# A change to a kernel

A Trainium2 kernel in raw Bass. Each change is traced through the code before it is run; then its result is given, and at the end why.

## The inputs

From the reference program:

~~~python
kernel_name = 'mk_decoder_preln_d1_seqx_r8_5ca915'
~~~

The reference program's inputs, by name, type and shape:

~~~text
x: float32 [8, 256, 128]
ctx_1024: float32 [8, 256, 128]
L0_attn_latent_queries: float32 [1, 64, 16, 8]
L0_attn_W_k: float32 [128, 128]
L0_attn_W_v: float32 [128, 128]
L0_attn_W_g: float32 [1024, 128]
L0_attn_W_p: float32 [128, 128]
L0_xattn_igate_kernel: float32 [384, 4]
L0_xattn_igate_bias: float32 [4]
L0_xattn_fgate_kernel: float32 [384, 4]
L0_xattn_fgate_bias: float32 [4]
L0_xattn_rms_scale: float32 [32]
L0_ffn_gate_w: float32 [8, 128]
L0_ffn_we_gate: float32 [8, 128, 128]
L0_ffn_we_up: float32 [8, 128, 128]
L0_ffn_we_down: float32 [8, 128, 128]
L0_ffn_ws_gate: float32 [256, 128]
L0_ffn_ws_up: float32 [256, 128]
L0_ffn_ws_down: float32 [128, 256]
~~~

## The kernel

This version passes the check below. Parts that the changes do not touch are left out, as marked.

~~~python
from contextlib import ExitStack
import numpy as np
import concourse.bass as bass
from concourse import mybir
ALU = mybir.AluOpType
ACT = mybir.ActivationFunctionType
AX_X = mybir.AxisListType.X
F32 = mybir.dt.float32
BF16 = mybir.dt.bfloat16
U32 = mybir.dt.uint32
F32R = mybir.dt.float32r
B, T, C = 8, 256, 128
P = 128
TT = T // P
NT = B * TT
H, L, D = 16, 64, 8
HP = H // 2
NH, HD = 4, 32
BH = B * NH
E, I = 8, 128
NSH = 2
CAP = 640
BLK = 4
NB = NT // BLK
WV = 2 * D + 1
VCOLS = HP * TT * WV
LN_EPS = 1e-5
RMS_EPS = 1e-6
ATTN_DVE_STEPS = 15
MIX_DVE_STEPS = 8
NEG = -1.0e30
WARM = 16
def constants():
# ... lines 34 to 39 left out
    return {
# ... lines 41 to 43 left out
        "latent_mask": np.tile(latent, (1, 8)).astype(np.float32),
        "causal_mask": np.where(i[:, None] <= i[None, :], 0.0, NEG).astype(np.float32),
        "before": (i[:, None] < i[None, :]).astype(np.float32),
        "expert_ids": np.tile(np.repeat(np.arange(E), NT)[None, :], (P, 1)).astype(np.float32),
    }
class Chain:
    def __init__(self, eng, sem):
        self.eng, self.sem, self.total, self.base, self.k = eng, sem, 0, 0, 0
    def loop(self, t, per):
        self.total += self.k
        self.base, self.per, self.k = self.total + t * per, per, 0
    def end(self, n):
        assert self.k == self.per, f"steps in the loop: {self.k}"
        self.total += n * self.per
        self.base, self.k = self.total, 0
    def count(self, ins):
        self.k += 1
        ins.then_inc(self.sem, 1)
    def wait(self):
        self.eng.wait_ge(self.sem, self.base + self.k)
    def step(self, ins):
        self.count(ins)
        self.wait()
def decoder_layer(nc, a, out):
    scale = 1.0 / float(np.sqrt(D))
    qk_scale = 1.0 / float(np.sqrt(HD))
    with ExitStack() as ctx:
        def sb(name, shape, dt=F32):
            return ctx.enter_context(nc.sbuf_tensor(name, shape, dt))
        def pb(name, shape):
            return ctx.enter_context(nc.psum_tensor(name, shape, F32))
        def sem(name):
            return ctx.enter_context(nc.semaphore(name))
# ... lines 77 to 96 left out
        before, before_b = sb("before_s", [P, P]), sb("before_b", [P, P], BF16)
# ... lines 98 to 106 left out
        ve1, ve2, ve3 = (sb(f"ve{i}", [P, TT]) for i in (1, 2, 3))
        rs1, rs2, rs3 = (sb(f"rs{i}", [P, TT]) for i in (1, 2, 3))
        nb1, nb2, nb3 = (sb(f"nb{i}", [P, TT]) for i in (1, 2, 3))
        xn1, xn2, xn3 = (sb(f"xn{i}", [P, TT, C]) for i in (1, 2, 3))
        xnT, xkT = sb("xnT", [C, T]), sb("xkT", [C, P])
        xn_hi, xn_lo = sb("xn_hi", [C, T], F32R), sb("xn_lo", [C, T], F32R)
# ... lines 113 to 151 left out
        ps3, ps4 = pb("ps3", [P, 512]), pb("ps4", [P, 512])
# ... lines 153 to 164 left out
        var1_v, var2_v, var3_v = sem("var1_v"), sem("var2_v"), sem("var3_v")
        rs1_p, rs2_p, rs3_p = sem("rs1_p"), sem("rs2_p"), sem("rs3_p")
        xn1_a, xn2_a, xn3_a = sem("xn1_a"), sem("xn2_a"), sem("xn3_a")
        kT_v, v_a, gsub_v, ssub_v, at_v, lat_v, wn_v, x1_v = (sem(n) for n in ("kT_v", "v_a", "gsub_v", "ssub_v", "at_v", "lat_v", "wn_v", "x1_v"))
        kkv_v, gt_mm, gT_a, gates_mm, gr_a, flog_a, m_v, em_a, emT_mm, emT_a, cs_v, gi_p, giT_mm, giT_a, neg_v, dif_p = (
            sem(n) for n in ("kkv_v", "gt_mm", "gT_a", "gates_mm", "gr_a", "flog_a", "m_v", "em_a", "emT_mm", "emT_a", "cs_v", "gi_p", "giT_mm", "giT_a", "neg_v", "dif_p"))
        d_mm, qk_mm, d_a, c_v, pv_mm, hs_a, ht_mm = (sem(n) for n in ("d_mm", "qk_mm", "d_a", "c_v", "pv_mm", "hs_a", "ht_mm"))
        var4_v, y_v, y2_p, x2_p, x3_mm, x3_a = (
            sem(n) for n in ("var4_v", "y_v", "y2_p", "x2_p", "x3_mm", "x3_a"))
# ... lines 174 to 192 left out
        GROUPS = (range(0, B - 2), range(B - 2, B))
# ... lines 194 to 217 left out
        def _(pool):
# ... lines 219 to 235 left out
            def scale_bias(var_ready, b, mv, ve, rs, nb, applied, done):
                pool.wait_ge(var_ready, b + 1)
                if isinstance(b, int) and b > 0:
                    pool.wait_ge(applied, b)
                own.count(pool.tensor_tensor(nb, mv[:, :, 0], minus[:], ALU.mult))
                own.step(pool.tensor_tensor(ve, mv[:, :, 1], ln_eps[:], ALU.add))
                own.step(pool.tensor_tensor(rs, ve, mhalf[:, 0:TT], ALU.pow))
                pool.tensor_tensor(nb, nb, rs, ALU.mult).then_inc(done, 1)
            mh4 = mhalf[:].rearrange("p (n h) -> p n h", n=TT)
            def low_part(b):
                pool.wait_ge(xnT_a, b + 1)
                pool.tensor_tensor(xn_lo[:], xnT[:], xn_hi[:].bitcast(F32), ALU.subtract).then_inc(xnlo_p, 1)
            def attn_step(t, front=True, nxt=True, tail=True):
                if front:
                    low_part(t + 1)
                if nxt:
                    scale_bias(var1_v, t + 2, mv1, ve1[:], rs1[:], nb1[:], xn1_a, rs1_p)
                if tail:
                    scale_bias(var2_v, t - 1, mv2, ve2[:], rs2[:], nb2[:], xn2_a, rs2_p)
            scale_bias(var1_v, 0, mv1, ve1[:], rs1[:], nb1[:], xn1_a, rs1_p)
            low_part(0)
# ... lines 257 to 269 left out
            def key_rows(i):
                pool.wait_ge(cs_v, i + 1)
                if i:
                    pool.wait_ge(giT_mm, i)
                pool.tensor_tensor(gi[:], gr[i][0:BH, :], cs[:], ALU.subtract).then_inc(gi_p, 1)
                pool.wait_ge(gi_p, i + 1)
                own.step(pool.tensor_tensor(dif[:], gi[:, P:T], gi[:, 0:P], ALU.subtract))
                own.step(pool.tensor_copy(dif_b[:], dif[:]))
                own.count(pool.tensor_copy(dif3[i][0:BH, :], dif_b[:]))
                own.step(pool.tensor_tensor(dif_r[:], dif[:], dif_b[:], ALU.subtract))
            def key_low(i):
                own.step(pool.tensor_copy(dif_b[:], dif_r[:]))
                own.step(pool.tensor_copy(dif3[i][BH:2 * BH, :], dif_b[:]))
                pool.tensor_tensor(dif3[i][2 * BH:3 * BH, :], dif_r[:], dif_b[:], ALU.subtract).then_inc(dif_p, 1)
                pool.wait_ge(dif_p, i + 1)
# ... lines 285 to 288 left out
            def mix_step(t):
                b = t - 2
                if 0 <= b < B:
                    pool.wait_ge(var4_v, b + 1)
                    own.step(pool.tensor_tensor(ve4[:], v4[:], rms_eps[:], ALU.add))
                    own.step(pool.tensor_tensor(rs4[:], ve4[:], mh4, ALU.pow))
                    pool.wait_ge(y_v, b + 1)
                    pool.tensor_tensor(y2.rearrange("p n (h d) -> p (n h) d", h=NH), y1[:].rearrange("p n (h d) -> p (n h) d", h=NH),
                                       rs4[:].rearrange("p n h -> p (n h)").unsqueeze(2).to_broadcast([P, TT * NH, HD]),
                                       ALU.mult).then_inc(y2_p, 1)
                    pool.wait_ge(y2_p, b + 1)
                    pool.tensor_tensor(x[:, tiles(b), :], x[:, tiles(b), :], y2, ALU.add).then_inc(x2_p, 1)
                if 0 <= t - 3 < B:
                    scale_bias(var3_v, t - 3, mv3[(t - 3) % 2], ve3[:], rs3[:], nb3[:], xn3_a, rs3_p)
            for t in range(B + 3):
                mix_step(t)
# ... lines 305 to 308 left out
            def sum_experts(k, first, experts=E):
                for e in range(1, experts):
                    pool.wait_ge(yw_v, k * E + e + 1)
                    if e > 1:
                        pool.wait_ge(acc_p, k * (E - 1) + e - 1)
                    elif not first:
                        pool.wait_ge(fin_v, k)
                    pool.tensor_tensor(acc[:], acc[:] if e > 1 else yw[0][:], yw[e % 2][:], ALU.add).then_inc(acc_p, 1)
# ... lines 317 to 321 left out
        def _(act):
# ... lines 323 to 327 left out
            def copy_gates(b):
                act.wait_ge(gt_mm, b + 1)
                if isinstance(b, int) and b >= GROUPS[1][0]:
                    act.wait_ge(gates_mm, 1)
                act.copy(gT[:].rearrange("p n (g b h) -> p (n g) b h", g=2, b=B)[:, :, bass.ds(b, 1), :],
                         gates_ps.rearrange("p (a o h) -> p a o h", o=1, h=NH)).then_inc(gT_a, 1)
            def gate_rows(i):
                act.wait_ge(gates_mm, i + 1)
                act.wait_ge(rows_ld, 16 * len(rows_loads))
                act.activation(gr[i][:], group_rows, ACT.Identity, bias=gate_bias[:]).then_inc(gr_a, 1)
            def log_parts(i):
                f = slice(BH, 2 * BH)
                act.wait_ge(gr_a, i + 1)
                own.step(act.activation(f_abs[f, :], gr[i][f, :], ACT.Abs))
                own.step(act.activation(f_exp[f, :], f_abs[f, :], ACT.Exp, scale=-1.0))
                act.activation(f_log[f, :], f_exp[f, :], ACT.Ln, bias=1.0).then_inc(flog_a, 1)
            def exp_m(i):
                act.wait_ge(m_v, i + 1)
                if i:
                    act.wait_ge(emT_mm, i)
                act.activation(em[:], m_row[:], ACT.Exp, scale=-1.0).then_inc(em_a, 1)
            def exp_gates(b, n, first):
                act.wait_ge(gsub_v, 2 * b + n + 1)
                if not first:
                    act.wait_ge(et_mm, 2 * b + n - 1)
                act.activation(g_exp[:, n, :], g_sub[:, n, :], ACT.Exp, scale=scale).then_inc(ge_a, 1)
            def copy_xnT(b):
                act.wait_ge(xn_mm, b + 1)
                act.copy(xkT[:].rearrange("c (n t) -> c n t", n=TT), ps3[:, 0:T].rearrange("c (n t) -> c n t", n=TT)[:, :, 0:L])
                act.copy(xn_hi[:], ps3[:, 0:T])
                act.copy(xnT[:], ps3[:, 0:T]).then_inc(xnT_a, 1)
            def normalise(t, rs, nb, xn, ready, done):
                act.wait_ge(ready, t + 1)
                for n in range(TT):
                    ins = act.activation(xn[:, n, :], x[:, t * TT + n, :], ACT.Identity, bias=nb[:, n:n + 1], scale=rs[:, n:n + 1])
                ins.then_inc(done, 1)
            normalise(0, rs1, nb1, xn1, rs1_p, xn1_a)
            copy_xnT(0)
            act.wait_ge(zero_p, 1)
            def copy_qT(b):
                act.wait_ge(q_mm, b + 1)
                act.copy(qT[:, toks(b)], ps3[:, T:2 * T]).then_inc(qT_a, 1)
            def step(t, front=True, nxt=True, tail=True, q=True):
                if front:
                    act.wait_ge(kT_v, t + 1)
                    if tail:
                        act.wait_ge(at_mm, t)
                    vps = ps3[:, 2 * P:3 * P].rearrange("q (p j) -> q p j", p=HP)
                    va = vaug[:, 0:HP * TT * WV].rearrange("q (p n j) -> q p n j", p=HP, n=TT)
                    act.copy(va[0:64, :, 0, 0:2 * D], vps[0:64])
                    act.copy(va[64:128, :, 1, 0:2 * D], vps[64:128]).then_inc(v_a, 1)
                if q:
                    normalise(t - 2, rs2, nb2, xn2, rs2_p, xn2_a)
                if nxt:
                    normalise(t + 1, rs1, nb1, xn1, rs1_p, xn1_a)
                if front and not tail:
                    exp_gates(t, 0, True)
                if front:
                    act.wait_ge(ssub_v, t + 1)
                    if tail:
                        act.wait_ge(pt_mm, t)
                    act.activation(prob[:], s_sub[:], ACT.Exp, scale=scale).then_inc(p_a, 1)
                if tail:
                    act.wait_ge(wt_mm, t)
                    act.copy(wu[:].rearrange("p g t -> p (g t)"), ps4[:]).then_inc(wu_a, 1)
                if q:
                    copy_qT(t - 2)
                if front and tail:
                    exp_gates(t, 0, False)
                if q:
                    copy_gates(t - 2)
                def copy_pT():
                    act.wait_ge(pt_mm, t + 1)
                    if tail:
                        act.wait_ge(at_mm, t)
                    act.copy(pT[:], ps1[:]).then_inc(pT_a, 1)
                def copy_eT(n, ps):
                    act.wait_ge(et_mm, 2 * t + n + 1)
                    act.copy(eT[:, :, n * P:(n + 1) * P], ps[:].rearrange("p (h t) -> p h t", h=HP)).then_inc(eT_a, 1)
                gates_first = not tail
                if nxt:
                    act.wait_ge(g_mm, 2 * t + 2)
                    copy_xnT(t + 1)
                elif front:
                    copy_pT()
                    gate_rows(0)
                    log_parts(0)
                    exp_gates(t, 1, False)
                if front:
                    if tail:
                        act.wait_ge(wt_mm, t)
                    if gates_first:
                        copy_eT(0, ps0)
                    if nxt:
                        copy_pT()
                    if not gates_first:
                        copy_eT(0, ps0)
                if tail:
                    act.wait_ge(wn_mm, t)
                    act.copy(wnT[:], ps4[:, 0:T]).then_inc(wnT_a, 1)
                if front:
                    if nxt:
                        exp_gates(t, 1, not tail)
                    copy_eT(1, ps2)
            step(0, tail=False, q=False)
            step(1, q=False)
            with act.Fori(2, B - 1) as t:
                step(t)
            step(B - 1, nxt=False)
            def copy_xT(b):
                act.wait_ge(x3_mm, b + 1)
                act.copy(xT[:, toks(b)], ps3[:, 0:T])
                act.copy(x_hi[:, toks(b)], ps3[:, 0:T]).then_inc(x3_a, 1)
            def copy_q_last(b):
                act.wait_ge(q_mm, b + 1)
                act.copy(qT[:, toks(b)], ps3[:, T:2 * T]).then_inc(qT_a, 1)
            def decays(b, h):
                act.wait_ge(d_mm, NH * b + h + 1)
                if b:
                    act.wait_ge(c_v, NH * (b - 1) + h + 1)
                act.wait_ge(giT_a, group_of(b) + 1)
                act.activation(decay[:, h, :], halves(ps0, h)[:, 0:T + P], ACT.Exp, bias=giT[:, NH * b + h:NH * b + h + 1]).then_inc(d_a, 1)
            group_cols = lambda i: slice(NH * GROUPS[i][0], NH * GROUPS[i][-1] + NH)
            def copy_gi(i):
                act.wait_ge(giT_mm, i + 1)
                act.copy(giT[:, group_cols(i)], ps3[:, 2 * T - BH:2 * T][:, group_cols(i)]).then_inc(giT_a, 1)
            def copy_em(i):
                act.wait_ge(emT_mm, i + 1)
                act.copy(emT[:, :, group_cols(i)],
                         ps3[:, T:T + TT * BH].rearrange("p (n r) -> p n r", n=TT)[:, :, group_cols(i)]).then_inc(emT_a, 1)
            def evacuate(b):
                act.wait_ge(pv_mm, b + 1)
                if b:
                    act.wait_ge(ht_mm, b)
                act.activation(hs[:], ps3[:, 0:T], ACT.Identity, scale=rms_c[:])
                act.activation(sqT, ps3[:, 0:T], ACT.Square)
                act.copy(ss, ps3[:, T:2 * T]).then_inc(hs_a, 1)
            def mix_step(t, after=None):
                if 1 <= t <= 2:
                    copy_gates(B - 3 + t)
                if t < B:
                    decays(t, 2)
                    decays(t, 3)
                if t == 2:
                    gate_rows(1)
                if t >= 4:
                    normalise(t - 4, rs3, nb3, xn3, rs3_p, xn3_a)
                if 1 <= t <= B:
                    evacuate(t - 1)
                if t == 2:
                    log_parts(1)
                if t + 1 < B:
                    decays(t + 1, 0)
                    decays(t + 1, 1)
                if after:
                    after()
                if t == 1:
                    copy_q_last(B - 1)
                if t == 4:
                    exp_m(1)
                if t >= 4:
                    copy_xT(t - 4)
                if t == 4:
                    copy_gi(1)
                    copy_em(1)
            exp_m(0)
            copy_gi(0)
            decays(0, 0)
            decays(0, 1)
            act.wait_ge(wt_mm, B)
            act.copy(wu[:].rearrange("p g t -> p (g t)"), ps4[:]).then_inc(wu_a, 1)
            decays(0, 2)
            decays(0, 3)
            normalise(B - 2, rs2, nb2, xn2, rs2_p, xn2_a)
            act.wait_ge(wn_mm, B)
            act.copy(wnT[:], ps4[:, 0:T]).then_inc(wnT_a, 1)
            copy_em(0)
            decays(1, 0)
            decays(1, 1)
            copy_q_last(B - 2)
            normalise(B - 1, rs2, nb2, xn2, rs2_p, xn2_a)
            def silu(n, par):
                act.wait_ge(gu_mm, n + 1)
                if not (isinstance(n, int) and n < 2):
                    act.wait_ge(hh_v, n - 1)
                act.activation(si[par][:], halves(ps0, par), ACT.Silu).then_inc(si_a, 1)
            for t in range(1, B - 1):
                mix_step(t)
            mix_step(B - 1, after=lambda: silu(0, 0))
            mix_step(B, after=lambda: silu(1, 1))
            normalise(B - 3, rs3, nb3, xn3, rs3_p, xn3_a)
            silu(2, 0)
            copy_xT(B - 3)
            silu(3, 1)
            silu(4, 0)
            normalise(B - 2, rs3, nb3, xn3, rs3_p, xn3_a)
            copy_xT(B - 2)
            normalise(B - 1, rs3, nb3, xn3, rs3_p, xn3_a)
            silu(5, 1)
            copy_xT(B - 1)
            act.wait_ge(lsub_v, 1)
            act.activation(lexp, lsub, ACT.Exp).then_inc(lexp_a, 1)
            for n in range(6, NSH * NB):
                silu(n, n % 2)
            with act.Fori(0, NB) as k:
                for e in range(E):
                    silu(routed(k, e), e % 2)
        @block.vector
        def _(dve):
            own = Chain(dve, dve_own)
            tt = dve.tensor_tensor
            def stats(b, bn):
                for n in range(TT):
                    own.count(dve.bn_stats(bn[:, n, :], x[:, b * TT + n, :]))
            def moments(bn, mv, done):
                for n in range(TT):
                    ins = dve.bn_aggr(mv[:, n, :], bn[:, n, :])
                    if n < TT - 1:
                        own.count(ins)
                ins.then_inc(done, 1)
            dve.wait_ge(x0_ld, 16)
            stats(0, bn1)
            own.wait()
            moments(bn1, mv1, var1_v)
            for j in range(2):
                half = slice(512 * j, 512 * j + 512)
                if j == 0:
                    dve.wait_ge(wg_ld, 16)
                dve.tensor_copy(wg_hi[:, half], wg[:, half]).then_inc(wghi_v, 1)
            for j in range(2):
                half = slice(512 * j, 512 * j + 512)
                dve.wait_ge(wghi_v, j + 1)
                tt(wg_lo[:, half], wg[:, half], wg_hi[:, half].bitcast(F32), ALU.subtract).then_inc(wglo_v, 1)
            dve.wait_ge(ident_ld, 16)
            own.step(dve.tensor_copy(ident_b[:], ident[:]))
            eye = ident[:].rearrange("p (h l) -> p h l", h=2)
            own.step(tt(rep_b[:].rearrange("p (h l) -> p h l", h=2), eye[:, 0:1, :].to_broadcast([P, 2, L]),
                        eye[:, 1:2, :].to_broadcast([P, 2, L]), ALU.add))
            dve.wait_ge(mask_ld, 16 * len(mask_loads))
            own.step(dve.tensor_copy(latent_mask_b[:], latent_mask[:]))
            own.step(dve.tensor_copy(causal_b[:], causal[:]))
            own.step(dve.tensor_copy(before_b[:], before[:]))
            dve.tensor_copy(pick_h[:], ident[:].rearrange("p (h d) -> p h d", h=NH)[:, :, 0]).then_inc(const_v, 1)
            dve.tensor_reduce(ones_h[:], ident[:].rearrange("p (h d) -> p h d", h=NH), AX_X, ALU.add).then_inc(const_v, 1)
            for part in range(3):
                dve.tensor_copy(pick[BH * part:BH * part + BH], ident[0:BH, 0:BH]).then_inc(const_v, 1)
            def subtract_max(ps, n_groups, mx, dst, ready, count, used, used_count, done):
                dve.wait_ge(ready, count)
                if used is not None:
                    dve.wait_ge(used, used_count)
                v = ps[:].rearrange("p (g l) -> p g l", g=n_groups)
                own.step(dve.tensor_reduce(mx, v, AX_X, ALU.max))
                tt(dst.rearrange("p (g l) -> p g l", g=n_groups), v, mx.unsqueeze(2).to_broadcast([P, n_groups, L]),
                   ALU.subtract).then_inc(done, 1)
            def keys(b, nxt=True):
                if nxt:
                    stats(b + 1, bn1)
                dve.wait_ge(kv_mm, b + 1)
                if not (isinstance(b, int) and b == 0):
                    dve.wait_ge(s_mm, b)
                own.step(tt(k1[:], ps3[:, 0:P], cos[:], ALU.mult))
                own.step(tt(k2[:], ps3[:, P:2 * P], sin[:], ALU.mult))
                tt(kT[:], k1[:], k2[:], ALU.add).then_inc(kT_v, 1)
                if nxt:
                    moments(bn1, mv1, var1_v)
            def weights(t):
                dve.wait_ge(wtr_mm, t)
                w = ps4[:].rearrange("p (g j) -> p g j", j=32)
                own.step(dve.reciprocal(w_rden[:].rearrange("p (g h) -> p g h", h=2), w[:, :, 2 * D:2 * D + 2]))
                tt(wn[:].rearrange("p n (g h d) -> p (n g) h d", h=2, d=D),
                   w[:, :, 0:2 * D].rearrange("p g (h d) -> p g h d", h=2),
                   w_rden[:].rearrange("p (g h) -> p g h", h=2).unsqueeze(3).to_broadcast([P, TT * HP, 2, D]),
                   ALU.mult).then_inc(wn_v, 1)
            def attn_residual(t):
                dve.wait_ge(pr_mm, t)
                tt(x[:, tiles(t - 1), :], x[:, tiles(t - 1), :], ps4[:, 0:T].rearrange("p (n c) -> p n c", n=TT),
                   ALU.add).then_inc(x1_v, 1)
                dve.wait_ge(x1_v, t)
            def step(t, front=True, nxt=2, tail=True, between=None):
                first = not tail
                if front:
                    if first:
                        subtract_max(ps0, H, g_max[:, 0, :], g_sub[:, 0, :], g_mm, 2 * t + 1,
                                     None if first else ge_a, 2 * t - 1, gsub_v)
                    subtract_max(ps1, 16, s_max[:], s_sub[:], s_mm, t + 1, None if first else p_a, t, ssub_v)
                    if not first:
                        subtract_max(ps0, H, g_max[:, 0, :], g_sub[:, 0, :], g_mm, 2 * t + 1,
                                     None if first else ge_a, 2 * t - 1, gsub_v)
                if tail:
                    weights(t)
                if front:
                    subtract_max(ps2, H, g_max[:, 1, :], g_sub[:, 1, :], g_mm, 2 * t + 2,
                                 None if first else ge_a, 2 * t, gsub_v)
                if between:
                    between()
                if nxt:
                    keys(t + 1, nxt=nxt == 2)
                if front:
                    dve.wait_ge(at_mm, t + 1)
                    av = ps1[:].rearrange("q (p w) -> q p w", p=HP)
                    den = av[:, :, 0:TT * WV].rearrange("q p (n j) -> q p n j", n=TT)[:, :, :, 2 * D]
                    own.step(dve.reciprocal(a_rden[:], den))
                    for h2 in range(2):
                        r = slice(64 * h2, 64 * h2 + 64)
                        chunks = av[r, :, 0:TT * WV].rearrange("q p (n j) -> q p n j", n=TT)
                        ins = tt(a_n[r], chunks[:, :, :, D * h2:D * h2 + D], a_rden[r].unsqueeze(3).to_broadcast([64, HP, TT, D]), ALU.mult)
                        if h2 < 1:
                            own.count(ins)
                    ins.then_inc(at_v, 1)
                if tail:
                    attn_residual(t)
# ... lines 639 to 652 left out
            def scan_rows(i):
                dve.wait_ge(flog_a, i + 1)
                own.step(dve.scalar_tensor_tensor(out=logf[:], in0=gr[i][f, :], scalar=0.0, in1=f_log[f, :],
                                                  op0=ALU.min, op1=ALU.subtract))
                if i:
                    dve.wait_ge(gi_p, i)
                dve.tensor_tensor_scan(cs[:], logf[:], zeros[:], 0.0, ALU.add, ALU.add).then_inc(cs_v, 1)
                if i:
                    dve.wait_ge(em_a, i)
                dve.tensor_tensor_scan(m_row[:], logf[:], gr[i][0:BH, :], -3.0e38, ALU.add, ALU.max).then_inc(m_v, 1)
            def neg_rows(i):
                dve.wait_ge(m_v, i + 1)
                own.count(tt(neg[:, 0:T], cs[:], m_row[:], ALU.subtract))
                own.step(tt(neg[:, T:T + P], cs[:, P:T], m_row[:, P:T], ALU.subtract))
                own.step(dve.tensor_copy(neg3[i][0:BH, :], neg[:]))
                own.step(tt(neg_r[:], neg[:], neg3[i][0:BH, :], ALU.subtract))
            def neg_low(i):
                own.step(dve.tensor_copy(neg3[i][BH:2 * BH, :], neg_r[:]))
                tt(neg3[i][2 * BH:3 * BH, :], neg_r[:], neg3[i][BH:2 * BH, :], ALU.subtract).then_inc(neg_v, 1)
# ... lines 672 to 685 left out
            def first_rows():
                scan_rows(0)
                neg_rows(0)
                neg_low(0)
            step(B - 1, nxt=0, between=first_rows)
            def low_part(b):
                dve.wait_ge(x3_a, b + 1)
                tt(x_lo[:, toks(b)], xT[:, toks(b)], x_hi[:, toks(b)].bitcast(F32), ALU.subtract).then_inc(xlo_v, 1)
            def weigh(b, h):
                dve.wait_ge(qk_mm, b + 1)
                dve.wait_ge(d_a, NH * b + h + 1)
                if b > 1 and h == 0:
                    dve.wait_ge(pv_mm, b - 1)
                dve.scalar_tensor_tensor(out=cc[b % 2][:, h, :], in0=score_bank(h)[:, 0:T + P], scalar=qk_scale,
                                         in1=decay[:, h, :], op0=ALU.mult, op1=ALU.mult).then_inc(c_v, 1)
# ... lines 701 to 715 left out
            def mixed_moments(b):
                dve.wait_ge(x2_p, b + 1)
                stats(b, bn3)
                own.wait()
                if b > 1:
                    dve.wait_ge(rs3_p, b - 1)
                moments(bn3, mv3[b % 2], var3_v)
            def mix_step(t):
                if t < B:
                    for h in range(NH):
                        weigh(t, h)
                if t >= 5:
                    low_part(t - 5)
                if 1 <= t <= B:
                    normaliser(t - 1)
                if t >= 2:
                    mixed_moments(t - 2)
                if t == 2:
                    scan_rows(1)
                if t == 3:
                    neg_rows(1)
                if t == 4:
                    neg_low(1)
# ... lines 739 to 751 left out
            def hidden(n, slot):
                dve.wait_ge(si_a, n + 1)
                if not (isinstance(n, int) and n < 4):
                    dve.wait_ge(dn_mm, n - 3)
                tt(hh[slot], halves(ps1, slot), si[slot % 2], ALU.mult).then_inc(hh_v, 1)
            def add_shared(k):
                dve.wait_ge(dn_mm, NSH * (k + 1))
                dve.wait_ge(xn3_a, min(B, (k + 1) * BLK // TT))
                xb = x[:, k * BLK:(k + 1) * BLK, :]
                tt(xb, xb, halves(ps2, 1).rearrange("p (n c) -> p n c", n=BLK), ALU.add).then_inc(sx_v, 1)
# ... lines 762 to 815 left out
            def places():
                dve.wait_ge(cnt_mm, 1)
                flat = lambda v: v.rearrange("p e n -> p (e n)")
                own.step(dve.tensor_copy(flat(tot), ps4[:, 3 * P:4 * P]))
                own.step(dve.tensor_tensor_scan(flat(pre), flat(carry[:]), flat(tot), 0.0, ALU.mult, ALU.add))
                own.step(tt(flat(pre), flat(pre), flat(tot), ALU.subtract))
                own.step(tt(flat(pos), ps4[:, 2 * P:3 * P], flat(pre), ALU.add))
                dve.scalar_tensor_tensor(out=comb, in0=pos, scalar=float(CAP), in1=ow,
                                         op0=ALU.is_lt, op1=ALU.mult).then_inc(comb_v, 1)
                dve.wait_ge(sx_v, NB)
                dve.wait_ge(comb_v, 1)
            def weighted(k, e, first=False):
                dve.wait_ge(dn_mm, routed(k, e) + 1)
                if not first or e >= 2:
                    dve.wait_ge(acc_p, k * (E - 1) + max(e - 2, 1) if e >= 2 else k * (E - 1))
                tt(yw[e % 2], halves(ps2, e).rearrange("p (n c) -> p n c", n=BLK),
                   comb[:, e, bass.ds(k * BLK, BLK)].unsqueeze(2).to_broadcast([P, BLK, C]), ALU.mult).then_inc(yw_v, 1)
            def finish(k):
                xb = x[:, bass.ds(k * BLK, BLK), :]
                dve.wait_ge(acc_p, (k + 1) * (E - 1))
                tt(xb, xb, acc, ALU.add).then_inc(fin_v, 1)
            def experts(k, first):
                for e in range(0, E, 2):
                    if e or not first:
                        hidden(routed(k, e), e % 4)
                        hidden(routed(k, e + 1), e % 4 + 1)
# ... lines 842 to 846 left out
                    if e:
                        weighted(k, e - 2, first)
                        weighted(k, e - 1, first)
                    elif not first:
                        weighted(k - 1, E - 2)
                        weighted(k - 1, E - 1)
# ... lines 853 to 865 left out
        def _(pe):
            mm = pe.matmul
            def gates_of(b):
                pe.wait_ge(rows_ld, 16 * len(rows_loads))
                pe.wait_ge(kkv_v, 1)
                pe.wait_ge(qT_a, b + 1)
                for n in range(TT):
                    cols = bass.ds(b * T + n * P, P)
                    out_n = gates_ps[:, 2 * NH * n:2 * NH * n + 2 * NH].rearrange("p (g h) -> p g h", g=2)
                    mm(out_n, ctxT[:, cols], gate_cols(kk), start=True, stop=False)
                    ins = mm(out_n, qT[:, cols], gate_cols(kq), start=False, stop=True)
                ins.then_inc(gt_mm, 1)
            def gate_rows(i):
                pe.wait_ge(gT_a, GROUPS[i][-1] + 2)
                for n in range(TT):
                    ins = pe.transpose(ps3[0:2 * BH, n * P:n * P + P], gT[:, n, :], ident[:])
                ins.then_inc(gates_mm, 1)
            def transpose_em(i):
                pe.wait_ge(em_a, i + 1)
                for n in range(TT):
                    ins = pe.transpose(ps3[:, T + n * BH:T + (n + 1) * BH], em[:, n * P:(n + 1) * P], ident[0:BH, 0:BH])
                ins.then_inc(emT_mm, 1)
            def transpose_gi(i):
                pe.wait_ge(gi_p, i + 1)
                pe.transpose(ps3[:, 2 * T - BH:2 * T], gi[:, 0:P], ident[0:BH, 0:BH]).then_inc(giT_mm, 1)
            def transpose_xn(b):
                pe.wait_ge(xn1_a, b + 1)
                for n in range(TT):
                    ins = pe.transpose(ps3[:, n * P:(n + 1) * P], xn1[:, n, :], ident[:])
                ins.then_inc(xn_mm, 1)
# ... lines 896 to 901 left out
            def keys_values(b):
                pe.wait_ge(xnT_a, b + 1)
                mm(ps3[:, 0:P], wk[:], xkT[:], start=True, stop=True)
                mm(ps3[:, P:2 * P], wkr[:], xkT[:], start=True, stop=True)
                mm(ps3[:, 2 * P:3 * P], xkT[:], wv[:], start=True, stop=True).then_inc(kv_mm, 1)
            keys_values(0)
            pe.wait_ge(wglo_v, 2)
            def heads(t, later):
                pe.wait_ge(eT_a, 2 * t)
                pe.wait_ge(lat_v, t)
                if later:
                    pe.wait_ge(x1_v, t - 1)
                for p in range(HP):
                    r = 32 * (p % 4)
                    ins = mm(ps4[r:r + 32, T * (p // 4):T * (p // 4) + T], lat[:, p, :], eT[:, p, :],
                             start=True, stop=True)
                ins.then_inc(wt_mm, 1)
            def transpose_heads(t):
                pe.wait_ge(wu_a, t)
                for n in range(TT):
                    for g in range(2):
                        ins = pe.transpose(ps4[:, (2 * n + g) * P:(2 * n + g + 1) * P], wu[:, g, n * P:(n + 1) * P], ident[:])
                ins.then_inc(wtr_mm, 1)
            def transpose_wn(t):
                pe.wait_ge(wn_v, t)
                for n in range(TT):
                    ins = pe.transpose(ps4[:, n * P:(n + 1) * P], wn[:, n, :], ident[:])
                ins.then_inc(wn_mm, 1)
            def project(t):
                pe.wait_ge(wnT_a, t)
                for n in range(TT):
                    ins = mm(ps4[:, n * P:(n + 1) * P], wnT[:, n * P:(n + 1) * P], wp[:], start=True, stop=True)
                ins.then_inc(pr_mm, 1)
            def transpose_xn2(b):
                pe.wait_ge(xn2_a, b + 1)
                pe.wait_ge(gT_a, b + 1)
                for n in range(TT):
                    ins = pe.transpose(ps3[:, T + n * P:T + n * P + P], xn2[:, n, :], ident[:])
                ins.then_inc(q_mm, 1)
            def step(t, front=True, nxt=True, tail=True, q=True):
                first = not tail
                def gates(n, ps):
                    if not first:
                        pe.wait_ge(eT_a, 2 * t - 1 + n)
                    for j in range(2):
                        for i, (xp, wp_) in enumerate(((xn_hi, wg_hi), (xn_hi, wg_lo), (xn_lo, wg_hi))):
                            ins = mm(ps[:, 512 * j:512 * j + 512], xp[:, n * P:(n + 1) * P], wp_[:, 512 * j:512 * j + 512],
                                     start=(i == 0), stop=(i == 2))
                    ins.then_inc(g_mm, 1)
                if front and first:
                    pe.wait_ge(xnlo_p, t + 1)
                    gates(0, ps0)
                if front:
                    pe.wait_ge(kT_v, t + 1)
                    if first:
                        pe.wait_ge(const_v, 5)
                        pe.wait_ge(zero_p, 1)
                        pe.wait_ge(attn_ld, 16 * len(attn_loads))
                    if not first:
                        pe.wait_ge(at_v, t)
                    sides = [(ps1[:, 512 * i:512 * i + 512], slice(64 * i, 64 * i + 64)) for i in range(2)]
# ... lines 963 to 968 left out
                    ins.then_inc(s_mm, 1)
                if front and not first:
                    pe.wait_ge(xnlo_p, t + 1)
                    gates(0, ps0)
                if tail:
                    heads(t, q)
                if q:
                    pe.wait_ge(v_a, t + 1)
                    transpose_xn2(t - 2)
                if front:
                    gates(1, ps2)
                if tail:
                    transpose_heads(t)
                if q and not nxt:
                    gates_of(t - 2)
                if nxt:
                    if q:
                        pe.wait_ge(qT_a, t - 1)
                    else:
                        pe.wait_ge(v_a, t + 1)
                    transpose_xn(t + 1)
                if q and nxt:
                    gates_of(t - 2)
                def transpose_gates(n, ps):
                    pe.wait_ge(ge_a, 2 * t + n + 1)
                    for p in range(HP):
                        ins = pe.transpose(ps[:, p * P:(p + 1) * P], g_exp[:, n, p * P:(p + 1) * P], ident[:])
                    ins.then_inc(et_mm, 1)
                gates_first = first
                if front:
                    if gates_first:
                        transpose_gates(0, ps0)
                    pe.wait_ge(p_a, t + 1)
                    for p in range(HP):
                        ins = pe.transpose(ps1[:, p * P:(p + 1) * P], prob[:, p * P:(p + 1) * P], ident[:])
                    ins.then_inc(pt_mm, 1)
                    if not nxt:
                        gate_rows(0)
                    if not gates_first:
                        transpose_gates(0, ps0)
                if tail:
                    transpose_wn(t)
                if nxt:
                    keys_values(t + 1)
                if front:
                    pe.wait_ge(pT_a, t + 1)
                    for p in range(HP):
                        w = p * TT * WV
                        ins = mm(ps1[:, p * P:p * P + TT * WV], pT[:, p * P:(p + 1) * P], vaug[:, w:w + TT * WV], start=True, stop=True)
                    ins.then_inc(at_mm, 1)
                if tail:
                    project(t)
                if front:
                    transpose_gates(1, ps2)
            step(0, tail=False, q=False)
            step(1, q=False)
            for t in range(2, B - 1):
                step(t)
            step(B - 1, nxt=False)
            def decay_logs(b, h):
                if b or h > 1:
                    pe.wait_ge(d_a, NH * b + h - 1)
                g, r, d = group_of(b), pick[:, NH * b + h:NH * b + h + 1].to_broadcast([3 * BH, P]), halves(ps0, h)
                if b == GROUPS[g][0] and h == 0:
                    pe.wait_ge(neg_v, g + 1)
                    pe.wait_ge(dif_p, g + 1)
                mm(d[:, 0:T + P], r, neg3[g][:], start=True, stop=True)
                mm(d[:, T:T + P], dif3[g][:], r, start=False, stop=True, skip_group_check=True)
                corners = d[:, 0:T + P].rearrange("p (n t) -> p n t", t=P)[:, 0:TT + 1:TT, :]
                mm(corners, ident_b[:], causal_b[:].unsqueeze(1).to_broadcast([P, TT, P]), start=False, stop=True,
                   skip_group_check=True).then_inc(d_mm, 1)
            def scores(b):
                if b:
                    pe.wait_ge(c_v, NH * b)
                for n in range(TT):
                    for h in range(NH):
                        rows = slice(HD * h, HD * h + HD)
                        cols = slice(0, T) if n == 0 else slice(T, T + P)
                        ins = mm(score_bank(h)[:, cols], ctxT[rows, b * T + n * P:b * T + n * P + P], qT[rows, b * T + n * P:(b + 1) * T],
                                 start=(n == 0), stop=True, skip_group_check=True)
                ins.then_inc(qk_mm, 1)
            def weigh_values(b):
                pe.wait_ge(c_v, NH * (b + 1))
                if b == 0:
                    pe.wait_ge(val_ld, 16)
                    pe.wait_ge(gT_a, B)
                elif b == 1:
                    pe.wait_ge(gr_a, 2)
                elif b == 4:
                    pe.wait_ge(emT_a, 2)
                elif b > 4:
                    pe.wait_ge(x3_a, b - 3)
                for src, col in ((vall, 0), (None, T)):
                    for n in range(TT):
                        for h in range(NH):
                            rows = slice(HD * h, HD * h + HD)
                            w = ones_f[:] if src is None else src[:, b * TT + n, rows]
                            m_ = cc[b % 2][:, h, 0:T] if n == 0 else cc[b % 2][:, h, T:T + P]
                            ins = mm(ps3[rows, col + n * P:col + T], w, m_, start=(n == 0 and col == 0), stop=True, skip_group_check=True)
                ins.then_inc(pv_mm, 1)
            def transpose_mixed(b):
                pe.wait_ge(hs_a, b + 1)
                if b == 0:
                    pe.wait_ge(x1_v, B)
                else:
                    pe.wait_ge(y_v, b)
                if b >= 4:
                    pe.wait_ge(x3_a, b - 3)
                    logits(b - 4)
                for n in range(TT):
                    pe.transpose(ps4[:, n * P:(n + 1) * P], hs[:, n * P:(n + 1) * P], ident[:])
                for i, (src, sel) in enumerate(((ss, pick_h), (sqT, ones_h))):
                    for n in range(TT):
                        o = T + (i * TT + n) * NH
                        ins = mm(ps4[:, o:o + NH], src[:, n * P:(n + 1) * P], sel[:], start=True, stop=True, skip_group_check=True)
                ins.then_inc(ht_mm, 1)
            def logits(b):
                if b == 0:
                    pe.wait_ge(exp_ld, 16 * len(exp_loads))
                for n in range(b * TT, b * TT + TT):
                    ins = mm(ps4[:, 3 * P + n * E:3 * P + n * E + E], xT[:, n * P:(n + 1) * P], gate_w[:, 0:E],
                             start=True, stop=True, skip_group_check=True)
                return ins
            def transpose_xn3(b):
                pe.wait_ge(xn3_a, b + 1)
                pe.wait_ge(hs_a, min(B, b + 4))
                if b:
                    pe.wait_ge(x3_a, b)
                for n in range(TT):
                    ins = pe.transpose(ps3[:, n * P:(n + 1) * P], xn3[:, n, :], ident[:])
                ins.then_inc(x3_mm, 1)
            def mix_step(t, after=None):
                if t < B:
                    scores(t)
                    if 1 <= t <= 2:
                        gates_of(B - 3 + t)
                    decay_logs(t, 2)
                    decay_logs(t, 3)
                if t == 2:
                    gate_rows(1)
                    decay_logs(t + 1, 0)
                    decay_logs(t + 1, 1)
                if 1 <= t <= B:
                    weigh_values(t - 1)
                if t != 2 and t + 1 < B:
                    decay_logs(t + 1, 0)
                    decay_logs(t + 1, 1)
                if after:
                    after()
                if 1 <= t <= B:
                    transpose_mixed(t - 1)
                if t == 1:
                    transpose_xn2(B - 1)
                if t == 4:
                    transpose_gi(1)
                    transpose_em(1)
                if t >= 4:
                    transpose_xn3(t - 4)
            transpose_gi(0)
            pe.wait_ge(eT_a, 2 * B - 1)
            decay_logs(0, 0)
            decay_logs(0, 1)
            heads(B, True)
            pe.wait_ge(at_v, B)
            pe.wait_ge(eT_a, 2 * B)
            scores(0)
            pe.wait_ge(giT_a, 1)
            transpose_em(0)
            transpose_heads(B)
            decay_logs(0, 2)
            decay_logs(0, 3)
            transpose_wn(B)
            decay_logs(1, 0)
            decay_logs(1, 1)
            project(B)
            pe.wait_ge(emT_a, 1)
            transpose_xn2(B - 2)
            for t in range(1, B - 1):
                mix_step(t)
            def up(n, e, k):
                par = e % 2
                if not (isinstance(n, int) and n < 2):
                    pe.wait_ge(si_a, n - 1)
                    pe.wait_ge(hh_v, n - 1)
                xh, xl = (v[:, bass.ds(k * BLK * P, BLK * P)] for v in (x_hi, x_lo))
                for ps, (hi, lo) in zip((ps0, ps1), we_parts):
                    for i, (w, cols) in enumerate(((hi, xh), (hi, xl), (lo, xh))):
                        ins = mm(halves(ps, par), w[:, e, :], cols, start=(i == 0), stop=(i == 2))
                ins.then_inc(gu_mm, 1)
            def down(n, e, slot, ps, add=False):
                pe.wait_ge(hh_v, n + 1)
                for m in range(BLK):
                    ins = mm(ps[:, m * P:(m + 1) * P], hh[slot][:, m * P:(m + 1) * P], we_d[:, e, :],
                             start=(m == 0 and not add), stop=True, skip_group_check=True)
                ins.then_inc(dn_mm, 1)
            def shared_down(k, js=range(NSH)):
                if k and js[0] == 0:
                    pe.wait_ge(sx_v, k)
                for j in js:
                    down(NSH * k + j, E + j, (NSH * k + j) % 4, halves(ps2, 1), add=j > 0)
            pe.wait_ge(exp_ld, 16 * len(exp_loads))
            pe.wait_ge(we_p, 2)
            def first_up():
                pe.wait_ge(xlo_v, BLK // TT)
                pe.wait_ge(c_v, NH * B - 3)
                pe.wait_ge(d_a, NH * B - 1)
                up(0, E, 0)
            def second_up():
                pe.wait_ge(d_a, NH * B)
                up(1, E + 1, 0)
            mix_step(B - 1, after=first_up)
            mix_step(B, after=second_up)
            pe.wait_ge(xlo_v, 2 * BLK // TT)
            up(2, E, 1)
            shared_down(0)
            transpose_xn3(B - 3)
            pe.wait_ge(y_v, B)
            logits(B - 4)
            up(3, E + 1, 1)
            pe.wait_ge(xlo_v, 3 * BLK // TT)
            up(4, E, 2)
            shared_down(1)
            transpose_xn3(B - 2)
            logits(B - 3)
            up(5, E + 1, 2)
            transpose_xn3(B - 1)
            logits(B - 2)
            shared_down(2, [0])
            pe.wait_ge(x3_a, B)
            logits(B - 1).then_inc(lg_mm, 1)
            pe.wait_ge(xlo_v, B)
            up(6, E, 3)
            shared_down(2, [1])
            up(7, E + 1, 3)
            up(routed(0, 0), 0, 0)
            shared_down(NB - 1)
            def count_before():
                pe.wait_ge(ohb_v, 1)
                ohf = ohb[:].rearrange("p e n -> p (e n)")
                mm(ps4[:, 2 * P:3 * P], before_b[:], ohf, start=True, stop=True)
                mm(ps4[:, 3 * P:4 * P], ones_b[:], ohf, start=True, stop=True).then_inc(cnt_mm, 1)
            def routed_down(k, e, first=False):
                if not first or e >= 2:
                    pe.wait_ge(yw_v, k * E + e - 1)
                elif e == 1:
                    pe.wait_ge(sx_v, NB)
                down(routed(k, e), e, e % 4, halves(ps2, e))
            def experts(k, first):
                for e in range(0, E, 2):
                    if e or not first:
                        up(routed(k, e), e, k)
                    up(routed(k, e + 1), e + 1, k)
                    if first and e == 2:
                        count_before()
                    if e:
                        routed_down(k, e - 2, first)
                        routed_down(k, e - 1, first)
                    elif not first:
                        routed_down(k - 1, E - 2)
                        routed_down(k - 1, E - 1)
            experts(0, True)
            with pe.Fori(1, NB) as k:
                experts(k, False)
            routed_down(NB - 1, E - 2)
            routed_down(NB - 1, E - 1)
def kernel(x, ctx_1024, L0_attn_latent_queries, L0_attn_W_k, L0_attn_W_v, L0_attn_W_g, L0_attn_W_p,
           L0_xattn_igate_kernel, L0_xattn_igate_bias, L0_xattn_fgate_kernel, L0_xattn_fgate_bias,
           L0_xattn_rms_scale, L0_ffn_gate_w, L0_ffn_we_gate, L0_ffn_we_up, L0_ffn_we_down,
           L0_ffn_ws_gate, L0_ffn_ws_up, L0_ffn_ws_down):
    import concourse.bacc as bacc
    from concourse.bass_utils import run_bass_kernel_spmd
    con = np.ascontiguousarray
    latents = np.asarray(L0_attn_latent_queries)[0]
    qblk = np.zeros((H, D, HP, 2, L), np.float32)
    for h in range(H):
        qblk[h, :, h // 2, h % 2, :] = latents[:, h, :].T
    wkT = np.asarray(L0_attn_W_k).T
    swap = np.arange(C) ^ 1
    ik, fk = np.asarray(L0_xattn_igate_kernel), np.asarray(L0_xattn_fgate_kernel)
    def gate_kernel(part):
        g = np.zeros((C, B, 2, B, NH), np.float32)
        for b in range(B):
            g[:, b, 0, b, :] = ik[part * C:(part + 1) * C]
            g[:, b, 1, b, :] = fk[part * C:(part + 1) * C]
        return g.reshape(C, B, 2 * BH)
    gate_w = np.zeros((C, 96), np.float32)
    gate_w[:, 0:E] = np.asarray(L0_ffn_gate_w).T
    def experts(routed, shared, down):
        r, s = np.asarray(routed), np.asarray(shared)
        s = s.reshape(C, NSH, I).transpose(1, 0, 2) if down else s.reshape(NSH, I, C)
        return con(np.concatenate([r, s]).transpose(2, 0, 1))
    arrays = {
# ... lines 1261 to 1265 left out
        "gate_bias": con(np.concatenate([np.tile(L0_xattn_igate_bias, B), np.tile(L0_xattn_fgate_bias, B)])[:, None]),
        "rms": con(np.broadcast_to(np.tile(L0_xattn_rms_scale, NH), (P, TT, C))),
# ... lines 1268 to 1274 left out
    ins = {n: nc.dram_tensor(f"in_{n}", v.shape, mybir.dt.from_np(v.dtype), kind="ExternalInput").ap() for n, v in arrays.items()}
    out = nc.dram_tensor("out", (B, T, C), F32, kind="ExternalOutput").ap()
# ... lines 1277 to 1280 left out
~~~

## The check

Each version is built for the chip and then run in the instruction-level simulator with its race detector on. The run must end, and the outputs must be finite and agree with the reference within bounds. A version can fail by a data race, a semaphore race, a deadlock, NaN or inf, wrong values, a read of memory that it has not written, or a refusal by the build. The simulator fills memory that was never written with NaN and refuses most reads of bytes that still belong to an earlier tile.

## Change 1, to the kernel above

~~~diff
--- before.py
+++ after.py
@@ -465,31 +465,35 @@
             def mix_step(t, after=None):
                 if 1 <= t <= 2:
                     copy_gates(B - 3 + t)
+                if t == 1:
+                    normalise(B - 1, rs2, nb2, xn2, rs2_p, xn2_a)
+                if t >= 3:
+                    evacuate(t - 1)
                 if t < B:
                     decays(t, 2)
                     decays(t, 3)
                 if t == 2:
                     gate_rows(1)
-                if t >= 4:
-                    normalise(t - 4, rs3, nb3, xn3, rs3_p, xn3_a)
-                if 1 <= t <= B:
+                if t < 3:
                     evacuate(t - 1)
                 if t == 2:
                     log_parts(1)
-                if t + 1 < B:
-                    decays(t + 1, 0)
-                    decays(t + 1, 1)
-                if after:
-                    after()
-                if t == 1:
-                    copy_q_last(B - 1)
-                if t == 4:
-                    exp_m(1)
                 if t >= 4:
                     copy_xT(t - 4)
                 if t == 4:
                     copy_gi(1)
                     copy_em(1)
+                if t + 1 < B:
+                    decays(t + 1, 0)
+                    decays(t + 1, 1)
+                if 3 <= t < B:
+                    normalise(t - 3, rs3, nb3, xn3, rs3_p, xn3_a)
+                if after:
+                    after()
+                if t == 1:
+                    copy_q_last(B - 1)
+                if t == 3:
+                    exp_m(1)
             exp_m(0)
             copy_gi(0)
             decays(0, 0)
@@ -505,7 +509,6 @@
             decays(1, 0)
             decays(1, 1)
             copy_q_last(B - 2)
-            normalise(B - 1, rs2, nb2, xn2, rs2_p, xn2_a)
             def silu(n, par):
                 act.wait_ge(gu_mm, n + 1)
                 if not (isinstance(n, int) and n < 2):
@@ -1098,32 +1101,38 @@
                     ins = pe.transpose(ps3[:, n * P:(n + 1) * P], xn3[:, n, :], ident[:])
                 ins.then_inc(x3_mm, 1)
             def mix_step(t, after=None):
+                if t >= 3:
+                    weigh_values(t - 1)
                 if t < B:
                     scores(t)
-                    if 1 <= t <= 2:
+                    if t < 3:
                         gates_of(B - 3 + t)
                     decay_logs(t, 2)
                     decay_logs(t, 3)
                 if t == 2:
                     gate_rows(1)
                     decay_logs(t + 1, 0)
+                if t < 3:
+                    weigh_values(t - 1)
+                    if t == 1:
+                        decay_logs(t + 1, 0)
                     decay_logs(t + 1, 1)
-                if 1 <= t <= B:
-                    weigh_values(t - 1)
-                if t != 2 and t + 1 < B:
+                if t == 4:
+                    pe.wait_ge(hs_a, t)
+                    transpose_gi(1)
+                    transpose_em(1)
+                if t >= 4:
+                    transpose_xn3(t - 4)
+                if t < 3 or not after:
+                    transpose_mixed(t - 1)
+                if 3 <= t < B - 1:
                     decay_logs(t + 1, 0)
                     decay_logs(t + 1, 1)
                 if after:
                     after()
-                if 1 <= t <= B:
                     transpose_mixed(t - 1)
                 if t == 1:
                     transpose_xn2(B - 1)
-                if t == 4:
-                    transpose_gi(1)
-                    transpose_em(1)
-                if t >= 4:
-                    transpose_xn3(t - 4)
             transpose_gi(0)
             pe.wait_ge(eT_a, 2 * B - 1)
             decay_logs(0, 0)
~~~

### Trace

1. The diff, hunk by hunk.
 - ACT `mix_step`: `normalise(B - 1, rs2...)` now sits at t == 1 (xn2, xn2_a). `evacuate(t - 1)` moves to the front for t >= 3 (ps3, hs, sqT, ss, hs_a). `copy_xT`, `copy_gi(1)` and `copy_em(1)` move before `decays(t + 1, ...)`. The rs3 normalise becomes `normalise(t - 3)` for 3 <= t < B (xn3, xn3_a). `exp_m(1)` moves from t = 4 to t = 3.
 - ACT prologue: the rs2 `normalise(B - 1)` is removed.
 - PE `mix_step`: `weigh_values(t - 1)` leads for t >= 3 (ps3, pv_mm). `decay_logs(3, 1)` follows `weigh_values(1)`. The gi/em/xn3 transposes move before `transpose_mixed`. There is a new `pe.wait_ge(hs_a, t)` at t == 4. With `after`, `transpose_mixed` follows it.

2. Call counts. The ACT rs3 normalises run t = 3..7, so b = 0..4; the code after the loop does 5, 6, 7. That makes eight. `evacuate` runs at t = 1, 2 in the `t < 3` branch and t = 3..8 in the front branch, so b = 0..7 once each. On PE, `transpose_mixed` runs for t = 1..6 through `not after` and for t = 7, 8 through `if after`. `decay_logs(t + 1, 0/1)`: t = 1 gives (2,0),(2,1); t = 2 gives (3,0),(3,1); t = 3..6 give b = 4..7. No call is lost or doubled, and d_mm keeps its order b, h.

3. Moved rs2 normalise. Does anything before it on ACT need it? `copy_gates(6)` waits gt_mm >= 7, from `gates_of(6)` after `scores(1)`; that needs qT_a >= 7 from `copy_q_last(6)` in the prologue and c_v >= 4 from decays already issued. The only printed xn2_a >= 8 wait is `transpose_xn2(B - 1)` at the end of PE step 1. ACT reaches `evacuate(0)` and hs_a after the normalise, and PE asks for hs_a >= 1 before that wait. Overwriting xn2 is safe because ACT passed q_mm >= 7 in `copy_q_last(B - 2)`, so `transpose_xn2(6)` has finished. Closed.

4. Step 2. PE: `scores(2)`, `gates_of(7)`, logs (2,2),(2,3), `gate_rows(1)`, log (3,0), `weigh_values(1)` on gr_a >= 2, log (3,1) on d_a >= 12. ACT: `copy_gates(7)`, decays (2,2),(2,3) reaching d_a = 12, `gate_rows(1)`, `evacuate(1)`, `log_parts(1)`, decays (3,0),(3,1). Each wait is met by something earlier in the other queue.

5. Does the leading `weigh_values(2)` at t = 3 overwrite ps3 while `evacuate(1)` reads it? PE ended step 2 with `transpose_mixed(1)`, whose first line is `pe.wait_ge(hs_a, b + 1)`, here 2. c_v >= 12 comes from `weigh(2, 0..3)`, fed by d_a = 12 and qk_mm = 3, both from step 2. ACT `evacuate(2)` waits pv_mm >= 3 and ht_mm >= 2, also satisfied. Then ACT decays (3,2),(3,3), and (4,0) needs d_mm >= 17; PE issues that after `transpose_mixed(2)`, which waits hs_a >= 3 and y_v >= 2. y_v = 2 depends on ht_mm >= 2, already given. No cycle in the printed lines; the body of `normaliser` is left out.

6. Is `normalise(0)` at ACT step 3 too early? It waits rs3_p >= 1. Pool's `mix_step(3)` first handles b = 1 (var4_v >= 2, y_v >= 2), then `scale_bias(var3_v, 0)`. var3_v = 1 comes from DVE step 2 after x2_p >= 1, from Pool step 2. In general ACT step t needs y_v >= t - 1, obtained from `transpose_mixed(t - 2)` in PE step t - 1. Pool's own wait xn3_a >= t - 3 is met by ACT step t - 1. The call site of `key_rows(1)` is left out; its cs_v >= 2 comes from DVE step 2 after flog_a = 2, from ACT step 2.

7. `exp_m(1)` at t = 3 waits m_v >= 2 (DVE step 2) and emT_mm >= 1 (prologue). DVE's second scan waits em_a >= 1, not 2. em is overwritten only after its first transpose. Closed.

8. Step 4. PE: `weigh_values(3)`, `scores(4)`, logs (4,2),(4,3) with d_a >= 17, 18 from ACT step 3, then hs_a >= 4. ACT begins with `evacuate(3)`, so that arrives. The gi and em transposes then write ps3 after the `ss` read has finished; this is what the new wait is for. `transpose_xn3(0)` needs xn3_a >= 1 from ACT step 3. ACT `copy_xT(0)` waits x3_mm >= 1, which follows all three transposes; the Trainium skill says matmuls complete in program order, so ACT reads ps3 with no PE write in flight there. The next PE write is `weigh_values(4)`, which waits emT_a >= 2, an increment on the last of the three ACT copies. No bank conflict.

9. xn3 reuse: `normalise(1)` at the end of ACT step 4 overwrites xn3 while `transpose_xn3(0)` might read it? `copy_xT(0)`, now earlier in that step, waited for x3_mm >= 1. At t = 5..7, `copy_xT(t - 4)` precedes `normalise(t - 3)` likewise. After the loop, `copy_xT(4)` of step 8 precedes `normalise(5)`. The reordering supplies the guard.

10. Step 5 and 6. `weigh_values(5)` at t = 6 wants x3_a >= 2, given by `copy_xT(1)` in ACT step 5. That copy needs `transpose_xn3(1)` on PE step 5: xn3_a >= 2, hs_a >= 5, x3_a >= 1, all earlier. `decay_logs(6, 0)` at PE step 5 wants neg_v >= 2 (DVE step 4) and dif_p >= 2 (Pool); ACT's giT_a >= 2 came in step 4. `evacuate(5)` overwrites hs with ht_mm >= 5 from PE step 5.

11. Step 7. PE: `weigh_values(6)` (x3_a >= 3), `scores(7)`, logs, `transpose_xn3(3)` with hs_a >= 7, then `first_up`: xlo_v >= 2 from DVE step 6, c_v >= 29, d_a >= 31. ACT `normalise(4)` before `silu(0, 0)` wants rs3_p >= 5, whose y_v >= 6 needs ht_mm = 6 from PE step 6; `transpose_mixed(6)` is not needed. Ps0 half 0 is free at d_a >= 31.

12. Step 8. `weigh_values(7)` waits c_v >= 32 and x3_a >= 4, met by `copy_xT(3)`. hs_a >= 7 was seen in `transpose_xn3(3)`, so ps3 is free. `second_up` writes ps1 half 1 with no c_v wait of its own; `weigh_values(7)` earlier in the queue already required c_v >= 32. `transpose_xn3(4)` needs hs_a >= 8 from `evacuate(7)`, whose ht_mm >= 7 is PE's previous step. `transpose_mixed(7)` follows with y_v >= 7, guarding ps4. Afterwards `logits(B - 4)` needs xT of b = 4, and x3_a >= 5 was waited in `transpose_xn3(5)`.

13. Weighing. Every moved ps3, xn2, xn3, hs and em access has an ordering wait, and the walks for t = 1..8 find no cycle. The riskiest new access is the leading `weigh_values(t - 1)` over ps3; `pe.wait_ge(hs_a, b + 1)` in `transpose_mixed`, together with the emT_a and x3_a waits, closes it. The remaining doubt lies in omitted lines: DVE's `normaliser`, its `hidden` placement and the buffer aliases. The forecast is a pass.

Verdict before the run: it passes the check (chance of passing: 89 in 100).

### Result

The version passed the check. It also gave the right result on a Trainium2 chip.

## Why change 1 passed

A near version failed with a data race:

~~~text
PsumBankConflict: PSUM bank conflict (core 0): PE WRITE(ps3) and the earlier Activation READ(ps3) both use PSUM bank 6, partitions 0-31, and nothing orders them: the earlier instruction is Activation instruction #198 and engine PE is only synchronized with Activation instructions through #193.
Prior Instruction I-868 : ACT Activation out=[dt.float32@latent_mask_s_set:[[512, 128], [1, 256]]] in=[dt.float32@ps3_set:[[512, 128], [1, 256]], 0, 1, 0] func=ActivationFunctionType.Square 
[cut]
~~~

From that version to this one:

~~~diff
--- before.py
+++ after.py
@@ -1119,4 +1119,5 @@
                     decay_logs(t + 1, 1)
                 if t == 4:
+                    pe.wait_ge(hs_a, t)
                     transpose_gi(1)
                     transpose_em(1)
~~~

The easiest place to break is PE step t == 4. The passing kernel ran `transpose_gi(1)` and `transpose_em(1)` after `transpose_mixed(3)`, whose `pe.wait_ge(hs_a, b + 1)` asked for hs_a >= 4. The change moves both ahead of that call. Their own waits, `gi_p` and `em_a`, say nothing about `evacuate(3)`, which reads `ps3[:, 0:T]` twice and `ps3[:, T:2 * T]` once before it raises hs_a.

The added `pe.wait_ge(hs_a, t)` asks for the same 4, so all three reads have ended before PE writes ps3.

The near version lacks only that line. Its message names a PE write to ps3 against an Activation read with func=Square, the second instruction of `evacuate`. The write is likely `transpose_gi(1)`, the first unguarded one; the message as cut does not name it. `transpose_xn3(0)` brings its own hs_a >= 4, but comes after both transposes.

The deciding rule is in the message and in the Trainium skill's page on PSUM: two engines on one bank and the same 32-partition quadrant need an order, even at disjoint columns.

After these writes, the ACT copies end with `copy_em(1)`, and `weigh_values(4)` waits for emT_a >= 2 before it writes ps3.

The trace in hindsight. The forecast was right. Step 8 decided it: it placed hs_a >= 4 before the gi and em transposes and said "this is what the new wait is for", which the near version's run bears out. Step 13 ranked the leading `weigh_values(t - 1)` as riskiest instead; that access is guarded as steps 5 and 8 say. Steps 5 and 6 left open the body of `normaliser` and the call of `key_rows(1)`, and step 12 relied on the left-out `score_bank`; the pass shows that no fault arose there in the simulator, and the chip run gave the right result.

To carry over. When PE writes to a PSUM bank are moved ahead of a call that began with a wait on the bank's reader, check that the moved writes carry that wait themselves, even if their columns differ from those being read or a later write in the same step has its own guard.
